# A change to a kernel

A Trainium2 kernel in raw Bass. Each change is traced through the code before it is run; then its result is given, and at the end why.

## The inputs

From the reference program:

~~~python
kernel_name = 'mk_xattn_ffn_d2_seqx_r8_52f7ee'
~~~

The reference program's inputs, by name, type and shape:

~~~text
x: float32 [8, 256, 128]
ctx_1024: float32 [8, 256, 128]
mask_Bx1xSxS2_ik1: int32 [8, 1, 256, 256]
L0_xattn_Wq: float32 [128, 128]
L0_xattn_bq: float32 [128]
L0_xattn_Wk: float32 [128, 128]
L0_xattn_bk: float32 [128]
L0_xattn_Wv: float32 [128, 128]
L0_xattn_bv: float32 [128]
L0_xattn_Wo: float32 [128, 128]
L0_xattn_bo: float32 [128]
L0_ffn_w1: float32 [512, 128]
L0_ffn_conv_w: float32 [512, 1, 3]
L0_ffn_conv_b: float32 [512]
L0_ffn_w2: float32 [128, 512]
L1_xattn_Wq: float32 [128, 128]
L1_xattn_bq: float32 [128]
L1_xattn_Wk: float32 [128, 128]
L1_xattn_bk: float32 [128]
L1_xattn_Wv: float32 [128, 128]
L1_xattn_bv: float32 [128]
L1_xattn_Wo: float32 [128, 128]
L1_xattn_bo: float32 [128]
L1_ffn_router_w: float32 [8, 128]
L1_ffn_fc1_w: float32 [8, 512, 128]
L1_ffn_fc2_w: float32 [8, 128, 512]
~~~

## The kernel

This version passes the check below. Parts that the changes do not touch are left out, as marked.

~~~python
import numpy as np
import concourse.bass as bass
from concourse import mybir
from contextlib import ExitStack
F32 = mybir.dt.float32
F32R = mybir.dt.float32r
BF16 = mybir.dt.bfloat16
I32 = mybir.dt.int32
U32 = mybir.dt.uint32
ALU = mybir.AluOpType
ACT = mybir.ActivationFunctionType
AX = mybir.AxisListType
# ... lines 13 to 71 left out
def build(nc, inp, out, stages=4):
    NB, S, D = inp["x"].shape
# ... lines 74 to 76 left out
    SETS, HPS = 4, 4
    HR = P // HPS
    FF = inp["L0_ffn_w1"].shape[0]
    FC = FF // P
    E, EH, _ = inp["L1_ffn_fc1_w"].shape
# ... lines 82 to 86 left out
    with ExitStack() as ctx:
# ... lines 88 to 91 left out
        ps = ctx.enter_context(nc.psum_tensor("ps", [P, 8, 512], F32))
        BANK_S = (0, 1)
        BANK_T = (2, 3, 4)
        BANK_O = (5, 6)
        BANK_M = 7
# ... lines 97 to 104 left out
        xnT_all = sb("xnT_all", [P, NB, S])
# ... lines 106 to 110 left out
        ffn_raw = raw[:, 8 * D:16 * D].rearrange("p (w c q) -> p w c q", w=2, c=FC)
        wq, wk, wv, wo, bq, bk, bv, bo = ([None, None] for _ in range(8))
        for l in range(2):
            wq[l], wk[l], wv[l], wo[l] = (sb(f"w{n}{l}", [P, D]) for n in "qkvo")
            bq[l], bk[l] = (sb(f"b{n}{l}", [P, 1]) for n in "qk")
            bv[l], bo[l] = sb(f"bv{l}", [P, 1]), sb(f"bo{l}", [P, D])
        bv_wide = sb("bv_wide", [P, 2, P])
        w1T = sb("w1T", [P, FC, P])
        w2T = sb("w2T", [P, FC, D], BF16)
        conv_w = sb("conv_w", [P, FC, 3])
        conv_b = sb("conv_b", [P, FC])
# ... lines 122 to 165 left out
        f_conv = in_fc2T(0).rearrange("p (c t) -> p c t", c=FC)
        f_act = in_fc2T(1).rearrange("p (c t) -> p c t", c=FC)
        f_round = in_fc2T(2).rearrange("p (i h) -> p i h", i=NT)
        f_int = sb("f_int", [P, NT, FF], BF16)
        f_intT = sb("f_intT", [P, NT, FC, P], BF16)
        fa = sb("fa", [P, 4, NT])
        fa_last = sb("fa_last", [P, NT])
# ... lines 173 to 212 left out
                self.v_ps, self.v_sb = s("v_ps"), s("v_sb")
                self.s_ps, self.s_max = s("s_ps"), s("s_max")
                self.m_hi, self.m_split = s("m_hi"), s("m_split")
                self.mT_ps, self.mT_sb = s("mT_ps"), s("mT_sb")
                self.m_in = [s("m_in_half0"), s("m_in_half1")]
                self.t_ps, self.p_sb = s("t_ps"), s("p_sb")
                self.pv = s("pv")
                self.o_sb = s("o_sb")
                self.oT_ps, self.rden, self.o_norm = s("oT_ps"), s("rden"), s("o_norm")
                self.nT_ps, self.nT_sb = s("nT_ps"), s("nT_sb")
                self.y_ps, self.x_new = s("y_ps"), s("x_new")
                if n == "a0":
                    return
                self.k_in, self.k_q = s("mask_in"), s("mask_q")
                self.kT_ps, self.kT_sb = s("maskT_ps"), s("maskT_sb")
                self.r_x, self.r_ps, self.r_log = s("router_x"), s("router_ps"), s("router_logits")
                self.x_hi, self.x_lo = s("x_hi"), s("x_lo")
        ln_pre, ln_a0, ln_f0, ln_a1 = Ln("pre"), Ln("a0"), Ln("f0"), Ln("a1")
        att = [Att("a0"), Att("a1")]
        fa_kept = sem("fa_kept")
        h_ps, h_tap, h_conv, h_act = sem("h_ps"), sem("h_tap"), sem("h_conv"), sem("h_act")
        g_ps, g_stat, g_round, g_int = sem("g_ps"), sem("g_stat"), sem("g_round"), sem("g_int")
        gi_ps, gi_sb, fy_ps, fx_new = sem("gi_ps"), sem("gi_sb"), sem("fy_ps"), sem("fx_new")
        route, r_exp = sem("route"), sem("router_exp")
        fc1_ps, h_sb, y_ps, y_used = sem("fc1_ps"), sem("h_sb"), sem("y_ps"), sem("y_used")
        block = ctx.enter_context(nc.Block())
        def exists(b):
            return not isinstance(b, int) or 0 <= b < NB
        def after(b, k):
            return not isinstance(b, int) or b > k
        def bodies(eng, body, after_first=None):
            for b in range(-2, 2):
                body(b, b % 2)
                if b == -2 and after_first is not None:
                    after_first()
            with eng.Fori(1, NB // 2 - 1) as t:
                body(t * 2, 0)
# ... lines 250 to 259 stand in the diff
            return x_res[:, bass.ds(b * NT, NT), :]
        def x_tile(b, i):
            return x_res[:, bass.ds(b * NT + i, 1), :].rearrange("p o d -> p (o d)")
        def hold(eng, semaphore, value):
            eng.wait_ge(semaphore, value)
            eng.sem_inc(held, 1)
        def minus_ones(eng, r):
            for j in range(HPS):
                last = eng.memset(k_blocks[r][j * HR:j * HR + 2, :, j, :].bitcast(F32), -1.0)
            last.then_inc(stack_zeroed, 1)
        def ln_stats(eng, s, b, produced):
            hold(eng, *produced)
            for i in range(NT):
                last = eng.bn_stats(ln_st[:, i, :], x_tile(b, i))
            last.then_inc(s.st, 1)
            hold(eng, s.st, b + 1)
            for i in range(NT):
                last = eng.bn_aggr(ln_mv[:, i, :], ln_st[:, i, :])
            last.then_inc(s.mv, 1)
        def ln_power(eng, s, b):
            hold(eng, s.mv, b + 1)
            eng.tensor_scalar(ln_ve[:, 0:NT], ln_mv[:, 0:NT, 1], LN_EPS, None, ALU.add).then_inc(s.ve, 1)
            eng.wait_ge(s.ve, b + 1)
            eng.tensor_tensor(ln_rstd[:, 0:NT], ln_ve[:, 0:NT], minus_half[:, 0:NT], ALU.pow).then_inc(s.rstd, 1)
        def ln_apply(eng, s, b, add_bias=None):
            eng.wait_ge(s.rstd, b + 1)
            eng.wait_ge(s.xT, b)
            for i in range(NT):
                last = eng.tensor_scalar(xn[:, i, :], x_tile(b, i), ln_mv[:, i, 0:1], ln_rstd[:, i:i + 1],
                                         ALU.subtract, ALU.mult)
            last.then_inc(s.xn, 1)
            if add_bias is not None:
                eng.wait_ge(s.xn, b + 1)
                eng.tensor_tensor(x_tiles(b), x_tiles(b),
                                  add_bias[:, None, :].to_broadcast([P, NT, D]), ALU.add).then_inc(s.q, 1)
        def quantise_rows(eng, s, b, part):
            if part == 0:
# ... lines 297 to 299 left out
                eng.tensor_scalar(qa[:, :, 1], qa[:, :, 0], QUANT_EPS, 1.0 / 127.0, ALU.max, ALU.mult).then_inc(s.q, 1)
            if part == 1:
# ... lines 302 to 304 left out
                for i in range(NT):
                    last = eng.tensor_scalar(xn[:, i, :], xn[:, i, :], qa[:, i, 2:3], ROUND, ALU.mult, ALU.add)
                last.then_inc(s.q, 1)
            if part == 2:
# ... lines 309 to 311 left out
                for i in range(NT):
                    last = eng.tensor_scalar(xn[:, i, :], xn[:, i, :], ROUND, qa[:, i, 1:2], ALU.subtract, ALU.mult)
# ... lines 314 to 338 left out
        def attention_sync(eng, l):
            a = att[l]
            def body(b, r):
                if exists(b + 2) and (l == 1 or after(b, -2)):
                    if after(b, -2):
# ... lines 344 to 347 left out
                    if l == 1:
                        if after(b, -2):
# ... lines 350 to 357 left out
                if exists(b + 2):
                    eng.wait_ge(a.qk_lo, b + 3)
                    if after(b, -1):
# ... lines 361 to 383 left out
        def _(eng):
# ... lines 385 to 393 left out
            for l in range(2):
# ... lines 395 to 397 left out
                eng.dma_start(bo[l][:, :], inp[f"L{l}_xattn_bo"].partition_broadcast(P)).then_inc(bias_loaded, DMA)
# ... lines 399 to 405 left out
            eng.dma_start(conv_w[:, :, :], inp["L0_ffn_conv_w"].rearrange("(c p) o k -> p (c o) k", p=P)).then_inc(ffn_loaded, DMA)
# ... lines 407 to 412 left out
            if stages >= 4:
# ... lines 414 to 419 left out
                with eng.Fori(0, NG) as g:
# ... lines 421 to 424 left out
            else:
                if stages == 1:
                    eng.wait_ge(ln_a0.xn, NB)
                elif stages == 2:
                    eng.wait_ge(ln_f0.xn, NB)
                    eng.wait_ge(ln_f0.q, NB)
# ... lines 431 to 434 left out
        def attention_gpsimd(eng, l, after_first=None):
            a = att[l]
            s = (ln_a0, ln_a1)[l]
            def body(b, r):
                if l == 1 and exists(b - 2):
                    eng.wait_ge(a.x_hi, b - 1)
                    eng.tensor_tensor(one(xlT_all, b - 2), r_x[:, :], one(xhT_all, b - 2).bitcast(F32),
                                      ALU.subtract).then_inc(a.x_lo, 1)
                if l == 1 and exists(b + 2):
# ... lines 444 to 447 left out
                    eng.tensor_scalar(mask_q[r][:, :, :], mask_in[:, :, :], -MASK_A * MASK_B, 1.0,
                                      ALU.mult, ALU.mult).then_inc(a.k_q, 1)
# ... lines 450 to 459 left out
            def max_parts(b, half):
                eng.wait_ge(a.s_max, b * 16 + half * 8 + 8)
                if after(b, 0):
# ... lines 463 to 465 left out
                eng.tensor_scalar(hi, src, 1.0, 1.0, ALU.mult, ALU.mult).then_inc(a.m_hi, 1)
# ... lines 467 to 470 left out
        def _(eng):
# ... lines 472 to 485 left out
            for half in range(2):
                t = slice(half * NB * NT // 2, (half + 1) * NB * NT // 2)
                eng.wait_ge(ln_pre.mv, half + 1)
                eng.tensor_scalar(ln_ve[:, t], ln_mv[:, t, 1], LN_EPS, None, ALU.add).then_inc(ln_pre.ve, 1)
                eng.wait_ge(ln_pre.ve, half + 1)
                eng.tensor_tensor(ln_rstd[:, t], ln_ve[:, t], minus_half[:, t], ALU.pow).then_inc(ln_pre.rstd, 1)
            def add_output_bias():
                eng.wait_ge(ln_pre.xn, 2)
                eng.wait_ge(bo_new, 2)
                eng.tensor_tensor(x_res[:, :, :], x_res[:, :, :],
                                  bo[0][:, None, :].to_broadcast([P, NB * NT, D]), ALU.add).then_inc(x_biased, 1)
            attention_gpsimd(eng, 0, add_output_bias)
            if stages >= 2:
                with eng.Fori(0, NB) as b:
                    ln_power(eng, ln_f0, b)
            if stages >= 3:
                attention_gpsimd(eng, 1)
        def attention_scalar(eng, l, after_first=None):
            a, at = att[l], AT[l]
            s = (ln_a0, ln_a1)[l]
            def body(b, r):
                for n in range(H):
                    if exists(b):
                        eng.wait_ge(a.t_ps, b * 16 + n + 1)
                        if n % HPS == 0 and (n >= 8 or after(b, 0)):
# ... lines 511 to 513 left out
                    if l == 0 and n == 0 and exists(b - 2):
                        eng.wait_ge(s.xT, b - 1)
                        eng.activation(one(xnT_all, b - 2), ps[:, BANK_M, 0:S], ACT.Copy).then_inc(s.xs, 1)
# ... lines 517 to 539 left out
                    if n == at["a_qk"] and exists(b + 2):
                        eng.wait_ge(a.qk_ps, b + 3)
                        if after(b, -2):
# ... lines 543 to 545 left out
                        eng.activation(qk_sum[:, 0, :], ps[:, BANK_M, 0:S], ACT.Identity, bias=bq[l][:, 0:1])
                        eng.activation(qk_sum[:, 1, :], ps[:, BANK_M, S:2 * S], ACT.Identity,
                                       bias=bk[l][:, 0:1]).then_inc(a.qk_sum, 1)
                    if n == at["a_q_hi"] and exists(b + 2):
                        eng.wait_ge(a.qk_sum, b + 3)
                        if after(b, -2):
                            eng.wait_ge(a.to_dram, (b + 2) * 2 * DMA)
                        high_part(0)
                    if n == at["a_k_hi"] and exists(b + 2):
                        high_part(1).then_inc(a.qk_hi, 1)
                    if n == at["a_out0"] and exists(b):
                        out_copy(b, 0)
                    if n == at["a_max0"] and exists(b + 1):
                        max_copy(b + 1, 0)
                    if l == 1 and n == at["a_mask"] and exists(b + 1):
                        eng.wait_ge(a.kT_ps, b + 2)
                        eng.activation(mask_k[1 - r][:, :, :].rearrange("p k q -> p (k q)"), ps[:, BANK_M, :],
                                       ACT.Copy, scale=-1.0 / MASK_A).then_inc(a.kT_sb, 1)
                    if l == 1 and n == 15 and exists(b - 1):
                        eng.wait_ge(s.xT, b)
                        eng.wait_ge(a.x_lo, b - 1)
                        eng.activation(r_x[:, :], ps[:, BANK_M, 0:S], ACT.Copy).then_inc(a.r_x, 1)
                        eng.activation(one(xhT_all, b - 1), ps[:, BANK_M, 0:S], ACT.Copy).then_inc(a.x_hi, 1)
            def high_part(w):
                return eng.activation(qk_parts[:, 4 * w:4 * w + 2, :], qk_sum[:, w, None, :].to_broadcast([P, 2, S]), ACT.Copy)
            def max_copy(b, half):
                eng.wait_ge(a.mT_ps, b * 2 + half + 1)
                if after(b, 0):
                    eng.wait_ge(a.m_in[half], b * 2 * DMA)
                elif l == 1:
                    eng.wait_ge(att[0].m_in[half], NB * 2 * DMA)
                bank = (BANK_M, BANK_O[0])[half]
                eng.activation(maxT[:, half, :, :].rearrange("p s q -> p (s q)"), ps[0:2 * HPS, bank, :],
                               ACT.Copy).then_inc(a.mT_sb, 1)
            def out_copy(b, half):
                eng.wait_ge(a.pv, b * 4 + 2 * half + 2)
                if after(b, 0):
                    eng.wait_ge(a.oT_ps, b * 2)
                eng.activation(o_raw[:, 2 * half:2 * half + 2, :].rearrange("p s q -> p (s q)"),
# ... lines 585 to 596 stand in the diff
                eng.wait_ge(g_ps, b * NT)
                eng.activation(f_act[:, :, :].rearrange("p c t -> p (c t)"),
                               f_conv[:, :, :].rearrange("p c t -> p (c t)"), ACT.Silu).then_inc(h_act, 1)
            def rounding(b):
                eng.wait_ge(g_stat, b * 5 + 5)
                eng.wait_ge(g_int, b * 2 * NT)
                for i in range(NT):
                    eng.activation(f_round[:, i, :], ps[:, 4 + i, :], ACT.Copy, scale=fa[:, 1, i:i + 1],
                                   bias=ROUND).then_inc(g_round, 1)
            def int_copy(b):
                for i in range(NT):
                    eng.wait_ge(gi_ps, b * NT + i + 1)
                    eng.wait_ge(fy_ps, b)
                    eng.activation(f_intT[:, i, :, :].rearrange("p c t -> p (c t)"),
                                   ps[:, 6, i * 256:(i + 1) * 256].bitcast(BF16), ACT.Copy).then_inc(gi_sb, 1)
# ... lines 612 to 633 stand in the diff
            eng.wait_ge(wT_ps, 1)
            eng.activation(wq[0][:, :], ps[:, BANK_M, 0:D], ACT.Copy, scale=QSCALE)
            for n, w in enumerate((wk, wv, wo)):
                last = eng.activation(w[0][:, :], ps[:, BANK_M, (n + 1) * D:(n + 2) * D], ACT.Copy)
            last.then_inc(wT_sb, 1)
            eng.wait_ge(bias_loaded, 8 * DMA)
            for l in range(2):
                eng.activation(bq[l][:, :], bq[l][:, :], ACT.Copy, scale=QSCALE).then_inc(bq_scaled, 1)
            eng.wait_ge(const_ready, 2)
            for l in range(2):
                eng.activation(bv_wide[:, l, :], zeros[:, 0:P], ACT.Identity, bias=bv[l][:, 0:1]).then_inc(bv_spread, 1)
            def pre_copies(half):
                for g in range(half * NB // 4, (half + 1) * NB // 4):
                    eng.wait_ge(ln_pre.xT, g + 1)
                    eng.activation(xnT_all[:, 2 * g:2 * g + 2, :].rearrange("p b t -> p (b t)"), ps[:, g, :],
                                   ACT.Copy).then_inc(ln_pre.xs, 1)
            def second_half():
                pre_copies(1)
                eng.wait_ge(w1_loaded, 4 * DMA)
                eng.activation(wq[1][:, :], w_raw[:, 4, :], ACT.Copy, scale=QSCALE).then_inc(wT_sb, 1)
            pre_copies(0)
            attention_scalar(eng, 0, second_half)
            if stages >= 2:
                for c in range(FC // 2):
                    eng.wait_ge(f_wT_ps, c + 1)
                eng.activation(w1T[:, :, :].rearrange("p c h -> p (c h)"), ps[:, 0, :], ACT.Copy).then_inc(f_wT_sb, 1)
                eng.activation(w2T[:, :, :].rearrange("p c h -> p (c h)"), ps[:, 1, :], ACT.Copy).then_inc(f_wT_sb, 1)
                eng.wait_ge(f_wT_ps, 3)
                eng.activation(routerT[:, :], ps[:, 2, 0:E], ACT.Copy).then_inc(f_wT_sb, 1)
                eng.wait_ge(f_tern, 8)
                ffn_scalar(eng)
            if stages >= 3:
                attention_scalar(eng, 1)
            if stages >= 4:
                for e in range(E):
                    eng.wait_ge(fc_ps, 2 * e + 1)
                    eng.activation(fc1_hi[:, e, :, :].rearrange("p c h -> p (c h)"), ps[:, 2 * (e % 2), :],
# ... lines 671 to 676 left out
                with eng.Fori(0, NG) as g:
# ... lines 678 to 684 left out
        def attention_vector(eng, l):
            a, at = att[l], AT[l]
            s = (ln_a0, ln_a1)[l]
            def body(b, r):
                for n in range(H):
                    if exists(b + 1):
# ... lines 691 to 694 left out
                        else:
                            hold(eng, a.s_ps, (b + 1) * 16 + n + 1)
                            for i in range(NT):
                                scored = ps[:, BANK_S[n % 2], i * S:(i + 1) * S]
                                last = eng.tensor_tensor_reduce(
                                    out=scored, in0=scored,
                                    in1=mask_q[1 - r][:, i, :], scale=1.0, scalar=-3.0e38, op0=ALU.add, op1=ALU.max,
                                    accum_out=row_max[:, i, n:n + 1])
                            last.then_inc(a.s_max, 1)
                    if n == at["d_norm"] and exists(b - 1):
# ... lines 705 to 710 left out
                        for i in range(NT):
                            eng.wait_ge(a.rden, t * 2 + i + 1)
                            eng.tensor_tensor(o_norm[:, i, :].rearrange("p (h d) -> p h d", d=DH), o_view[i][:, :, 0:DH],
                                              rden[:, i, :, None].to_broadcast([P, H, DH]), ALU.mult).then_inc(a.o_norm, 1)
                    if n == at["d_res"] and exists(b - 1):
# ... lines 716 to 718 left out
                        else:
                            eng.wait_ge(ln_f0.q, b)
                        eng.tensor_tensor(x_tiles(b - 1), ps[:, BANK_O[1], S:2 * S].rearrange("p (i d) -> p i d", i=NT),
                                          x_tiles(b - 1), ALU.add).then_inc(a.x_new, 1)
                        ln_stats(eng, s, b - 1, (a.x_new, b))
                    if n == at["d_ln"] and exists(b - 1):
                        ln_apply(eng, s, b - 1)
# ... lines 726 to 728 left out
        def routing(eng):
            eng.wait_ge(att[1].r_log, NB)
            eng.tensor_reduce(r_max[:, :], r_logit[:, :, :], AX.X, ALU.max).then_inc(route, 1)
            eng.wait_ge(route, 1)
            eng.tensor_tensor(r_logit[:, :, :], r_logit[:, :, :], r_max[:, :, None].to_broadcast([P, NTT, E]),
                              ALU.subtract).then_inc(route, 1)
            eng.wait_ge(r_exp, 1)
            eng.tensor_reduce(r_sum[:, :], r_logit[:, :, :], AX.X, ALU.add).then_inc(route, 1)
            eng.wait_ge(route, 3)
            eng.reciprocal(r_sum[:, :], r_sum[:, :]).then_inc(route, 1)
            eng.wait_ge(route, 4)
            eng.tensor_tensor(r_logit[:, :, :], r_logit[:, :, :], r_sum[:, :, None].to_broadcast([P, NTT, E]),
                              ALU.mult).then_inc(route, 1)
            eng.wait_ge(route, 5)
            for i in range(NTT):
                last = eng.max(r_top[:, i, :], r_logit[:, i, :])
            last.then_inc(route, 1)
            eng.wait_ge(route, 6)
            for i in range(NTT):
                eng.max_index(r_idx[:, i, :], r_top[:, i, :], r_logit[:, i, :])
            eng.tensor_tensor(r_den[:, :], r_top[:, :, 0], r_top[:, :, 1], ALU.add).then_inc(route, 1)
            eng.wait_ge(route, 7)
            eng.tensor_scalar(r_den[:, :], r_den[:, :], 1e-9, None, ALU.max).then_inc(route, 1)
            eng.tensor_copy(r_idf[:, :, :], r_idx[:, :, 0:2])
            eng.wait_ge(route, 8)
            eng.reciprocal(r_den[:, :], r_den[:, :]).then_inc(route, 1)
            eng.wait_ge(route, 9)
            eng.tensor_tensor(r_w[:, :, :], r_top[:, :, 0:2], r_den[:, :, None].to_broadcast([P, NTT, 2]),
                              ALU.mult).then_inc(route, 1)
            eng.wait_ge(route, 10)
            for k in range(2):
                last = eng.tensor_tensor(r_pick[:, k, :, :], iota_e[:, None, :].to_broadcast([P, NTT, E]),
                                         r_idf[:, :, k:k + 1].to_broadcast([P, NTT, E]), ALU.is_equal)
            last.then_inc(route, 1)
            eng.wait_ge(route, 11)
            for k in range(2):
                last = eng.tensor_tensor(r_pick[:, k, :, :], r_pick[:, k, :, :],
                                         r_w[:, :, k:k + 1].to_broadcast([P, NTT, E]), ALU.mult)
            last.then_inc(route, 1)
            eng.wait_ge(route, 12)
# ... lines 769 to 787 stand in the diff
                    last.then_inc(g_stat, 1)
                eng.wait_ge(g_stat, b * 5 + 2)
                if after(b, 0):
                    eng.wait_ge(g_round, b * NT)
                eng.tensor_scalar(fa[:, 3, :], fa[:, 0, :], QUANT_EPS, 1.0 / 127.0, ALU.max, ALU.mult).then_inc(g_stat, 1)
                eng.wait_ge(g_stat, b * 5 + 3)
                if after(b, 0):
                    eng.wait_ge(fa_kept, b)
                eng.reciprocal(fa[:, 1, :], fa[:, 3, :]).then_inc(g_stat, 1)
                eng.tensor_scalar(fa[:, 2, :], fa[:, 3, :], wq_stat[:, 3:4], None, ALU.mult).then_inc(g_stat, 1)
            def quant_clip(b):
                for i in range(NT):
                    eng.wait_ge(g_round, b * NT + i + 1)
                    eng.wait_ge(gi_ps, b * NT)
                    eng.tensor_scalar(f_round[:, i, :], f_round[:, i, :], ROUND, 127.0, ALU.subtract,
                                      ALU.min).then_inc(g_int, 1)
# ... lines 804 to 835 stand in the diff
            def pre_stats(half):
                tiles = range(half * NB * NT // 2, (half + 1) * NB * NT // 2)
                eng.wait_ge(x_loaded[half], DMA)
                for n in tiles:
                    last = eng.bn_stats(ln_st[:, n, :], x_res[:, n, :])
                last.then_inc(ln_pre.st, 1)
                eng.wait_ge(ln_pre.st, half + 1)
                for n in tiles:
                    last = eng.bn_aggr(ln_mv[:, n, :], ln_st[:, n, :])
                last.then_inc(ln_pre.mv, 1)
            def pre_apply(half):
                eng.wait_ge(ln_pre.rstd, half + 1)
                for n in range(half * NB * NT // 2, (half + 1) * NB * NT // 2):
                    last = eng.tensor_scalar(xn_all[:, n, :], x_res[:, n, :], ln_mv[:, n, 0:1], ln_rstd[:, n:n + 1],
                                             ALU.subtract, ALU.mult)
                last.then_inc(ln_pre.xn, 1)
            pre_stats(0)
            pre_stats(1)
            pre_apply(0)
            eng.wait_ge(cast_ready, 2)
            minus_ones(eng, 0)
            pre_apply(1)
            minus_ones(eng, 1)
            eng.wait_ge(const_ready, 3)
            eng.tensor_scalar(neg_mask_eye[:, :], ident[:, :], -MASK_A, None, ALU.mult).then_inc(cast_ready, 1)
            eng.tensor_copy(ident_bf[:, :], ident[:, :])
            for l in range(2):
                eng.wait_ge(bo_ps, l + 1)
                eng.wait_ge(bias_loaded, 8 * DMA)
                eng.tensor_tensor(bo[l][:, :], ps[:, BANK_T[l], 0:D], bo[l][:, :], ALU.add).then_inc(bo_new, 1)
            eng.wait_ge(ffn_loaded, 5 * DMA)
            for w in range(2):
                eng.tensor_reduce(wq_stat[:, w:w + 1], ffn_raw[:, w, :, :], AX.XY, ALU.add,
                                  apply_absolute_value=True).then_inc(f_stat, 1)
            eng.wait_ge(f_mean, 1)
            eng.tensor_scalar(wq_stat[:, 2:4], ps[:, BANK_T[2], 0:2], QUANT_EPS, None, ALU.max).then_inc(f_tern, 1)
            eng.wait_ge(f_tern, 1)
            eng.reciprocal(wq_stat[:, 6:8], wq_stat[:, 2:4]).then_inc(f_tern, 1)
            eng.wait_ge(f_tern, 2)
            for w in range(2):
                eng.tensor_scalar(ffn_raw[:, w, :, :], ffn_raw[:, w, :, :], wq_stat[:, 6 + w:7 + w], ROUND,
                                  ALU.mult, ALU.add).then_inc(f_tern, 1)
# ... lines 878 to 883 left out
            eng.tensor_scalar(conv_w[:, :, :], conv_w[:, :, :], wq_stat[:, 2:3], None, ALU.mult).then_inc(f_tern, 1)
# ... lines 885 to 889 left out
            if stages >= 4:
# ... lines 891 to 897 left out
                with eng.Fori(0, NG) as g:
                    for e in range(E):
# ... lines 900 to 902 left out
                        for i in range(GT):
# ... lines 904 to 906 left out
                            last = eng.scalar_tensor_tensor(out=xt, in0=ps[:, 4 + e % 2, i * P:(i + 1) * P], scalar=wt,
                                                            in1=xt, op0=ALU.mult, op1=ALU.add)
                        last.then_inc(y_used, 1)
        def attention_tensor(eng, l, after_first=None):
            a, at = att[l], AT[l]
            s = (ln_a0, ln_a1)[l]
            src_ln = (ln_pre, ln_f0)[l]
            M = BANK_M
# ... lines 915 to 927 left out
            def scores(b, r, n):
# ... lines 929 to 931 left out
                if n >= 2 or after(b, 0):
                    eng.wait_ge(a.s_max, b * 16 + n - 1)
                bank = BANK_S[n % 2]
                for i in range(NT):
                    mm = eng.matmul(ps[:, bank, i * S:(i + 1) * S], q_stack[r][:, st, i * P:(i + 1) * P],
                                    k_blocks[r][:, st, j, :], start=True, stop=True)
                mm.then_inc(a.s_ps, 1)
            def shifted(b, r, n):
# ... lines 940 to 945 left out
                if n >= 3 or after(b, 0):
# ... lines 947 to 951 left out
                for k in range(NT):
                    mm = eng.matmul(ps[:, bank, k * S:(k + 1) * S], k_blocks[r][:, st, j, k * P:(k + 1) * P],
                                    q_stack[r][:, st, :], start=(l == 0), stop=(l == 0 or k == NT - 1))
                mm.then_inc(a.t_ps, 1)
            def weighted_v(b, r, st):
                eng.wait_ge(a.p_sb, b * 16 + st * HPS + HPS)
                if st == 0:
                    eng.wait_ge(a.v_sb, b + 1)
                    if after(b, 0):
# ... lines 961 to 963 left out
                if st == 2 and (after(b, 0)):
# ... lines 965 to 967 left out
                for k in range(NT):
                    for j in range(HPS):
                        mm = eng.matmul(ps[j * HR:(j + 1) * HR, bank, col:col + S], v_aug[r][:, k, st * HPS + j, :],
                                        probs[:, st % 2, j, k, :], start=(k == 0), stop=(k == NT - 1),
                                        tile_position=(0, j * HR))
                mm.then_inc(a.pv, 1)
            def max_transposes(b, half):
                bank = (M, BANK_O[0])[half]
                eng.wait_ge(a.m_split, b * 2 + half + 1)
                for st in range(2):
                    for i in range(NT):
                        mm = eng.transpose(ps[0:2 * HPS, bank, st * S + i * P:st * S + (i + 1) * P],
                                           max_split[:, i, half, st, :, :].bitcast(F32).rearrange("p m j -> p (m j)"),
                                           ident[:, :])
                mm.then_inc(a.mT_ps, 1)
            def extras(b, r, n):
                if n == at["ctx"] and exists(b + 2):
# ... lines 985 to 991 left out
                    for i in range(NT):
                        mm = eng.transpose(ps[:, M, i * P:(i + 1) * P], ctx_in[:, i, :], ident[:, :])
                    mm.then_inc(a.cT_ps, 1)
                if n == at["max1"] and exists(b):
                    if after(b, 0):
                        eng.wait_ge(a.o_sb, b * 2 - 1)
                    max_transposes(b, 1)
                if n == at["qk"] and exists(b + 2):
                    eng.wait_ge(a.cT_sb, b + 3)
                    if l == 0:
                        eng.wait_ge(src_ln.xs, NB // 2 if after(b, -2) else NB // 4)
                    elif not after(b, -2):
                        eng.wait_ge(src_ln.xs, NB)
                    xT = xnT_all[:, bass.ds(b + 2, 1), :].rearrange("p o t -> p (o t)")
                    eng.matmul(ps[:, M, 0:S], wq[l][:, :], xT, start=True, stop=True)
                    eng.matmul(ps[:, M, S:2 * S], wk[l][:, :], ctxT[r][:, :], start=True, stop=True).then_inc(a.qk_ps, 1)
                if n == at["v"] and exists(b + 1):
# ... lines 1009 to 1012 left out
                    for i in range(NT):
                        mm = eng.matmul(ps[:, M, i * D:(i + 1) * D], ctxT[1 - r][:, i * P:(i + 1) * P], wv[l][:, :],
                                        start=True, stop=True)
                    mm.then_inc(a.v_ps, 1)
                if l == 1 and n == at["mask"] and exists(b + 1):
                    eng.wait_ge(a.k_q, b + 2)
                    eng.wait_ge(a.v_sb, b + 2)
                    for k in range(NT):
                        for i in range(NT):
                            mm = eng.transpose(ps[:, M, k * S + i * P:k * S + (i + 1) * P],
                                               mask_q[1 - r][:, i, k * P:(k + 1) * P], ident[:, :])
                    mm.then_inc(a.kT_ps, 1)
                if n == at["max0"] and exists(b + 1):
                    eng.wait_ge(*((a.v_sb, b + 2) if l == 0 else (a.kT_sb, b + 2)))
                    max_transposes(b + 1, 0)
                if n == at["x"] and exists(b - 1):
                    if exists(b + 1):
                        eng.wait_ge(a.mT_sb, b * 2 + 3)
                    elif exists(b - 2):
                        eng.wait_ge(*((s.xs, b - 1) if l == 0 else (a.r_log, b - 1)))
                    xn_transposes(eng, s, b - 1, M, 0, (s.q, b * 5) if l == 0 else (s.xn, b))
                if l == 1 and n == 15 and exists(b - 1):
                    eng.wait_ge(a.r_x, b)
                    eng.wait_ge(a.x_hi, b)
                    for i in range(NT):
                        mm = eng.matmul(ps[:, M, i * E:(i + 1) * E], r_x[:, i * P:(i + 1) * P], routerT[:, :],
                                        start=True, stop=True)
                    mm.then_inc(a.r_ps, 1)
                output_steps(b, n)
            def output_steps(b, n):
                if not exists(b - 1):
                    return
                if n == at["outT"]:
                    eng.wait_ge(a.o_sb, b * 2)
                    if exists(b):
                        eng.wait_ge(a.mT_sb, b * 2 + 2)
                    for i in range(NT):
                        for st in range(SETS):
                            mm = eng.transpose(ps[:, BANK_O[1 - i], st * P:(st + 1) * P], o_raw[:, st, i * P:(i + 1) * P],
                                               ident[:, :])
                        mm.then_inc(a.oT_ps, 1)
                if n == at["normT"]:
                    eng.wait_ge(a.o_norm, b * 2)
                    for i in range(NT):
                        mm = eng.transpose(ps[:, BANK_O[1], i * P:(i + 1) * P], o_norm[:, i, :], ident[:, :])
                    mm.then_inc(a.nT_ps, 1)
                if n == at["y"]:
                    eng.wait_ge(a.nT_sb, b)
                    for i in range(NT):
                        mm = eng.matmul(ps[:, BANK_O[1], S + i * D:S + (i + 1) * D], o_normT[:, i * P:(i + 1) * P],
                                        wo[l][:, :], start=True, stop=True)
# ... lines 1064 to 1073 stand in the diff
                    eng.wait_ge(g_round, b * NT)
                    for c in range(FC):
                        mm = eng.transpose(ps[:, 4 + i, c * P:(c + 1) * P], f_act[:, c, i * P:(i + 1) * P], ident[:, :])
                    mm.then_inc(g_ps, 1)
            def int_transposes(b):
                for i in range(NT):
                    eng.wait_ge(g_int, b * 2 * NT + NT + i + 1)
                    eng.wait_ge(gi_sb, b * NT + i)
                    bank = ps[:, 6, i * 256:(i + 1) * 256].bitcast(BF16)
                    for c in range(FC):
                        mm = eng.transpose(bank[:, c * P:(c + 1) * P], f_int[:, i, c * P:(c + 1) * P], ident_bf[:, :])
                    mm.then_inc(gi_ps, 1)
            def output(b):
                eng.wait_ge(gi_sb, b * NT + NT)
                eng.wait_ge(ln_f0.xs, b)
                for i in range(NT):
                    for c in range(FC):
                        mm = eng.matmul(ps[:, 7, i * P:(i + 1) * P], f_intT[:, i, c, :], w2T[:, c, :],
                                        start=(c == 0), stop=(c == FC - 1))
# ... lines 1093 to 1114 stand in the diff
            eng.wait_ge(const_ready, 3)
            eng.wait_ge(w_loaded, 4 * DMA)
            for n in range(4):
                mm = eng.transpose(ps[:, BANK_M, n * D:(n + 1) * D], w_raw[:, n, :], ident[:, :])
            mm.then_inc(wT_ps, 1)
            def pre_transposes(half):
                eng.wait_ge(ln_pre.xn, half + 1)
                for g in range(half * NB // 4, (half + 1) * NB // 4):
                    for i in range(2 * NT):
                        mm = eng.transpose(ps[:, g, i * P:(i + 1) * P], xn_all[:, 2 * g * NT + i, :], ident[:, :])
                    mm.then_inc(ln_pre.xT, 1)
            pre_transposes(0)
            eng.wait_ge(wT_sb, 1)
            def small_products():
                pre_transposes(1)
                eng.wait_ge(bv_spread, 2)
                eng.wait_ge(w1_loaded, 4 * DMA)
                eng.wait_ge(ln_pre.xs, NB // 2)
                for l in range(2):
                    eng.matmul(ps[:, BANK_T[l], 0:D], bv_wide[:, l, :], wo[l][:, :], start=True, stop=True).then_inc(bo_ps, 1)
                eng.wait_ge(const_ready, 8)
                eng.wait_ge(f_stat, 2)
                eng.matmul(ps[:, BANK_T[2], 0:2], mean_ones[:, :], wq_stat[:, 0:2], start=True, stop=True).then_inc(f_mean, 1)
            attention_tensor(eng, 0, small_products)
            if stages >= 2:
                eng.wait_ge(f_tern, 7)
                eng.wait_ge(att[0].s_max, NB * 16)
                for w in range(2):
                    for c in range(FC):
                        mm = eng.transpose(ps[:, w, c * P:(c + 1) * P], ffn_raw[:, w, c, :], ident[:, :])
                    mm.then_inc(f_wT_ps, 1)
                eng.transpose(ps[:, 2, 0:E], router_raw[:, :], ident[0:E, 0:E]).then_inc(f_wT_ps, 1)
                eng.wait_ge(f_wT_sb, 3)
                eng.wait_ge(att[0].p_sb, NB * 16)
                eng.wait_ge(att[0].x_new, NB)
                eng.wait_ge(ln_a0.xs, NB)
                ffn_tensor(eng)
            if stages >= 3:
                eng.wait_ge(ln_f0.xs, NB)
                attention_tensor(eng, 1)
            if stages >= 4:
                eng.wait_ge(att[1].x_new, NB)
                for e in range(E):
# ... lines 1158 to 1161 left out
                    for c in range(EC):
                        mm = eng.transpose(ps[:, 2 * (e % 2), c * P:(c + 1) * P], fc_raw[:, e % 2, 0, c * P:(c + 1) * P],
                                           ident[:, :])
                    mm.then_inc(fc_ps, 1)
                    for c in range(EC):
                        mm = eng.transpose(ps[:, 2 * (e % 2) + 1, c * P:(c + 1) * P],
                                           fc_raw[:, e % 2, 1, c * P:(c + 1) * P], ident[:, :])
                    mm.then_inc(fc_ps, 1)
# ... lines 1170 to 1174 left out
                def up(g, e, c):
                    if e > 0 or after(g, 0):
# ... lines 1177 to 1182 left out
                def down(g, e, i):
# ... lines 1184 to 1187 left out
                    for c in range(EC):
                        mm = eng.matmul(ps[:, 4 + e % 2, i * P:(i + 1) * P], hT[:, e % 2, c, i * P:(i + 1) * P],
                                        fc2T[:, e, c, :], start=(c == 0), stop=(c == EC - 1))
                    if i == GT - 1:
                        mm.then_inc(y_ps, 1)
# ... lines 1193 to 1201 left out
                with eng.Fori(1, NG) as g:
                    group(g)
_INPUTS = (
    ["x", "ctx_1024", "mask_Bx1xSxS2_ik1"]
    + [f"L0_xattn_{n}" for n in ("Wq", "bq", "Wk", "bk", "Wv", "bv", "Wo", "bo")]
    + ["L0_ffn_w1", "L0_ffn_conv_w", "L0_ffn_conv_b", "L0_ffn_w2"]
    + [f"L1_xattn_{n}" for n in ("Wq", "bq", "Wk", "bk", "Wv", "bv", "Wo", "bo")]
# ... lines 1209 to 1223 left out
~~~

## The check

Each version is built for the chip and then run in the instruction-level simulator with its race detector on. The run must end, and the outputs must be finite and agree with the reference within bounds. A version can fail by a data race, a semaphore race, a deadlock, NaN or inf, wrong values, a read of memory that it has not written, or a refusal by the build. The simulator fills memory that was never written with NaN and refuses most reads of bytes that still belong to an earlier tile.

## Change 1, to the kernel above

~~~diff
--- before.py
+++ after.py
@@ -250,10 +250,16 @@
                 body(t * 2 + 1, 1)
             for b in range(NB - 2, NB + 2):
                 body(b, b % 2)
-        def batches(eng, step, end, first=0):
-            step(first)
-            with eng.Fori(first + 1, end) as b:
-                step(b)
+        def ffn_steps(eng, step):
+            for b in range(-1, 2):
+                step(b, b % 2)
+            with eng.Fori(1, NB // 2 - 1) as t:
+                step(t * 2, 0)
+                step(t * 2 + 1, 1)
+            for b in range(NB - 2, NB + 1):
+                step(b, b % 2)
+        def hidden_ps(r, c):
+            return ps[:, 2 * r + c // 2, c % 2 * S:c % 2 * S + S]
         def one(t, b):
             return t[:, bass.ds(b, 1)].rearrange("p o f -> p (o f)")
         def x_tiles(b):
@@ -585,12 +591,12 @@
                                ps[:, BANK_O[half], :], ACT.Copy).then_inc(a.o_sb, 1)
             bodies(eng, body, after_first)
         def ffn_scalar(eng):
-            def taps(b):
+            def taps(b, r):
                 for c in range(FC):
-                    eng.wait_ge(h_ps, b * FC + c + 1)
+                    eng.wait_ge(h_ps, b * 2 + c // 2 + 1)
                     if c == 0:
                         eng.wait_ge(h_act, b)
-                    eng.activation(f_conv[:, c, :], ps[:, c, 0:S], ACT.Identity, scale=conv_w[:, c, 1:2],
+                    eng.activation(f_conv[:, c, :], hidden_ps(r, c), ACT.Identity, scale=conv_w[:, c, 1:2],
                                    bias=conv_b[:, c:c + 1]).then_inc(h_tap, 1)
             def silu(b):
                 eng.wait_ge(h_conv, b * 2 * FC + 2 * FC)
@@ -612,22 +618,18 @@
             def xT_copy(b):
                 eng.wait_ge(ln_f0.xT, b + 1)
                 eng.activation(one(xnT_all, b), ps[:, 7, S:2 * S], ACT.Copy).then_inc(ln_f0.xs, 1)
-            taps(0)
-            silu(0)
-            rounding(0)
-            taps(1)
-            silu(1)
-            def step(b):
-                int_copy(b - 1)
-                rounding(b)
-                taps(b + 1)
-                silu(b + 1)
-                xT_copy(b - 1)
-            batches(eng, step, NB - 1, 1)
-            int_copy(NB - 2)
-            rounding(NB - 1)
-            xT_copy(NB - 2)
-            int_copy(NB - 1)
+            def step(b, r):
+                if exists(b + 1):
+                    taps(b + 1, 1 - r)
+                if exists(b - 1):
+                    int_copy(b - 1)
+                if exists(b - 2):
+                    xT_copy(b - 2)
+                if exists(b):
+                    rounding(b)
+                if exists(b + 1):
+                    silu(b + 1)
+            ffn_steps(eng, step)
             xT_copy(NB - 1)
         @block.scalar
         def _(eng):
@@ -769,19 +771,21 @@
             eng.tensor_tensor(w_te[:, :, :], r_pick[:, 0, :, :], r_pick[:, 1, :, :], ALU.add).then_inc(route, 1)
             hold(eng, route, 13)
         def ffn_vector(eng):
-            def conv(b):
+            def conv(b, r):
                 for c in range(FC):
                     eng.wait_ge(h_tap, b * FC + c + 1)
-                    eng.scalar_tensor_tensor(out=f_conv[:, c, 1:S], in0=ps[:, c, 0:S - 1], scalar=conv_w[:, c, 0:1],
+                    eng.scalar_tensor_tensor(out=f_conv[:, c, 1:S], in0=hidden_ps(r, c)[:, 0:S - 1], scalar=conv_w[:, c, 0:1],
                                              in1=f_conv[:, c, 1:S], op0=ALU.mult, op1=ALU.add).then_inc(h_conv, 1)
                 for c in range(FC):
                     eng.wait_ge(h_conv, b * 2 * FC + c + 1)
-                    eng.scalar_tensor_tensor(out=f_conv[:, c, 0:S - 1], in0=ps[:, c, 1:S], scalar=conv_w[:, c, 2:3],
+                    eng.scalar_tensor_tensor(out=f_conv[:, c, 0:S - 1], in0=hidden_ps(r, c)[:, 1:S], scalar=conv_w[:, c, 2:3],
                                              in1=f_conv[:, c, 0:S - 1], op0=ALU.mult, op1=ALU.add).then_inc(h_conv, 1)
+            def keep_factors(b):
+                if after(b, 0):
+                    eng.wait_ge(fx_new, b)
+                eng.wait_ge(g_stat, b * 5 + 5)
+                eng.tensor_copy(fa_last[:, :], fa[:, 2, :]).then_inc(fa_kept, 1)
             def quant_scale(b):
-                if after(b, 0):
-                    eng.wait_ge(fx_new, b - 1)
-                    eng.tensor_copy(fa_last[:, :], fa[:, 2, :]).then_inc(fa_kept, 1)
                 for i in range(NT):
                     eng.wait_ge(g_ps, b * NT + i + 1)
                     last = eng.tensor_reduce(fa[:, 0, i:i + 1], ps[:, 4 + i, :], AX.X, ALU.max, apply_absolute_value=True)
@@ -804,32 +808,28 @@
                 for i in range(NT):
                     eng.wait_ge(g_int, b * 2 * NT + i + 1)
                     eng.tensor_scalar(f_int[:, i, :], f_round[:, i, :], -128.0, None, ALU.max).then_inc(g_int, 1)
-            def residual(b, factors):
+            def residual(b):
                 eng.wait_ge(fy_ps, b + 1)
-                if factors is fa_last:
-                    eng.wait_ge(fa_kept, b + 1)
+                eng.wait_ge(fa_kept, b + 1)
                 for i in range(NT):
                     last = eng.scalar_tensor_tensor(out=x_tile(b, i), in0=ps[:, 7, i * P:(i + 1) * P],
-                                                    scalar=factors[:, i:i + 1], in1=x_tile(b, i), op0=ALU.mult, op1=ALU.add)
+                                                    scalar=fa_last[:, i:i + 1], in1=x_tile(b, i), op0=ALU.mult, op1=ALU.add)
                 last.then_inc(fx_new, 1)
                 ln_stats(eng, ln_f0, b, (fx_new, b + 1))
-            conv(0)
-            quant_scale(0)
-            conv(1)
-            quant_clip(0)
-            def step(b):
-                quant_scale(b)
-                residual(b - 1, fa_last)
-                conv(b + 1)
-                ln_apply(eng, ln_f0, b - 1, bo[1])
-                quant_clip(b)
-            batches(eng, step, NB - 1, 1)
-            quant_scale(NB - 1)
-            residual(NB - 2, fa_last)
-            ln_apply(eng, ln_f0, NB - 2, bo[1])
-            quant_clip(NB - 1)
-            residual(NB - 1, fa[:, 2, :])
-            ln_apply(eng, ln_f0, NB - 1, bo[1])
+            def step(b, r):
+                if exists(b - 1):
+                    keep_factors(b - 1)
+                if exists(b):
+                    quant_scale(b)
+                if exists(b + 1):
+                    conv(b + 1, 1 - r)
+                if exists(b - 1):
+                    residual(b - 1)
+                if exists(b):
+                    quant_clip(b)
+                if exists(b - 1):
+                    ln_apply(eng, ln_f0, b - 1, bo[1])
+            ffn_steps(eng, step)
         @block.vector
         def _(eng):
             eng.memset(k_blocks[0][:, :, :, :].bitcast(F32), 0.0).then_inc(cast_ready, 1)
@@ -1064,10 +1064,13 @@
                     mm.then_inc(a.y_ps, 1)
             bodies(eng, body, after_first)
         def ffn_tensor(eng):
-            def hidden(b):
+            def hidden(b, r):
+                if after(b, 1):
+                    eng.wait_ge(h_conv, (b - 1) * 2 * FC)
                 for c in range(FC):
-                    eng.wait_ge(h_conv, b * 2 * FC)
-                    eng.matmul(ps[:, c, 0:S], w1T[:, c, :], one(xnT_all, b), start=True, stop=True).then_inc(h_ps, 1)
+                    mm = eng.matmul(hidden_ps(r, c), w1T[:, c, :], one(xnT_all, b), start=True, stop=True)
+                    if c % 2 == 1:
+                        mm.then_inc(h_ps, 1)
             def act_transposes(b):
                 eng.wait_ge(h_act, b + 1)
                 for i in range(NT):
@@ -1093,22 +1096,19 @@
                 mm.then_inc(fy_ps, 1)
             def tokens(b):
                 xn_transposes(eng, ln_f0, b, 7, S, (ln_f0.xn, b + 1))
-            hidden(0)
-            act_transposes(0)
-            hidden(1)
-            act_transposes(1)
-            def step(b):
-                int_transposes(b - 1)
-                hidden(b + 1)
-                output(b - 1)
-                tokens(b - 1)
-                act_transposes(b + 1)
-            batches(eng, step, NB - 1, 1)
-            int_transposes(NB - 2)
-            output(NB - 2)
-            tokens(NB - 2)
-            int_transposes(NB - 1)
-            output(NB - 1)
+            hidden(0, 0)
+            def step(b, r):
+                if exists(b - 1):
+                    int_transposes(b - 1)
+                if exists(b - 2):
+                    tokens(b - 2)
+                if exists(b + 2):
+                    hidden(b + 2, r)
+                if exists(b - 1):
+                    output(b - 1)
+                if exists(b + 1):
+                    act_transposes(b + 1)
+            ffn_steps(eng, step)
             tokens(NB - 1)
         @block.tensor
         def _(eng):
~~~

### Trace

1. The hunks in order.
- Hunk 1: `batches` is replaced by `ffn_steps` (b = -1, 0, 1, then a `Fori`, then NB-2..NB); `hidden_ps(r, c)` is bank `2r + c//2`, columns `c%2*S` onward.
- Hunk 2: `taps` waits `h_ps >= 2b + c//2 + 1` and reads `hidden_ps`.
- Hunk 3: the scalar order becomes taps, int_copy, xT_copy(b-2), rounding, silu.
- Hunk 4: `conv` reads `hidden_ps`; the `fa_last` copy moves into `keep_factors`.
- Hunk 5: `residual` always uses `fa_last`; new vector order.
- Hunk 6: `hidden` waits `h_conv >= (b-1)*2*FC` and increments `h_ps` on odd c only.
- Hunk 7: new tensor order, `hidden` two batches ahead.

2. Sizes. `bank = ps[:, 6, i*256:(i+1)*256].bitcast(BF16)` holds 512 bf16 = FC*P, so FC = 4; NT = 2, S = 256. r=0 uses banks 0,1 and r=1 banks 2,3, each 2*256 = 512 columns. The loop covers b = 2..NB-3. Parities: `hidden(b+2, r)` and `taps(b+1, 1-r)` both give batch k the parity k%2; `hidden(0, 0)` matches, and step -1 has r=1 for `hidden(1, 1)`.

3. Matmul against readers. `hidden(k)` gives 2 increments; `taps(k)` c=0,1 wait 2k+1 (bank 2r complete), c=2,3 wait 2k+2. The Trainium skill (PSUM — Partial Sum Buffer) states matmuls complete in program order, so the increment on c=1 covers c=0. `hidden(k)` waits `h_conv >= 8(k-1)`, all of conv(k-2), which itself waited on every `h_tap` of k-2. For k=2 that is 8. The reuse of banks by TensorE is closed. `start=True` for c=1 clears bits, not the data of c=0.

4. ScalarE against VectorE in one bank: is it ordered? Before the change each c had its own bank `ps[:, c, 0:S]`. Now c=0 and c=1 share bank 2r. For batch 0:
- ScalarE: taps c=0 reads bank 0 columns 0:256, `h_tap` = 1; taps c=1 waits only `h_ps >= 1` and reads bank 0 columns 256:512.
- VectorE: conv c=0 waits `h_tap >= b*FC + c + 1` = 1 and reads `hidden_ps(0, 0)[:, 0:S-1]`, bank 0, all 128 partitions.
Taps c=1 has no wait on `h_conv`, and conv c=0 has no wait on `h_tap >= 2`. Both become ready the moment taps c=0 ends. The same holds for c=2,3 in bank 1: conv c=2 waits `h_tap >= 3` while taps c=3 reads bank 1. The same skill page states that any two engines on one bank and quadrant collide, a ScalarE read with a VectorE read included, and at disjoint columns too. In step -1 VectorE runs only `conv(0, 0)` and ScalarE only `taps(0, 0)` then `silu(0)`, so no other wait separates them. In later steps conv(b+1) follows `quant_scale(b)`, which waits on `g_ps` from TensorE, not on taps(b+1). This is an unordered bank conflict, first met at batch 0.

5. Bank 7. ScalarE `xT_copy(b-2)` reads columns 256:512 after `ln_f0.xT >= b-1`. TensorE `output(b-1)` waits `ln_f0.xs >= b-1`, the copy of b-2, so it is ordered after; `residual(b-1)` waits `fy_ps >= b`, hence later still. `tokens(b-2)` waits `xn >= b-1`, after `residual(b-2)` on VectorE via `fx_new`. The body of `xn_transposes` is left out. The write over xT_copy(b-3) follows output(b-2), which waited `xs >= b-2`. Closed. At the tail, `tokens(NB-1)` follows output(NB-1), which waited `xs >= NB-1`.

6. Banks 4,5. `act_transposes(k)` waits `g_round >= 2k`; rounding(k-1) waited `g_stat >= 5(k-1)+5`, after the reduces. `rounding(k)` reads after `g_stat >= 5k+5`, so it does not overlap the VectorE reduce. Unchanged in effect.

7. Bank 6. `int_copy(k)` i=0 waits `gi_ps >= 2k+1`; `int_transposes` i=1 waits `gi_sb >= 2k+1`. These lines are not altered and alternate strictly.

8. `fa` and `fa_last`. `keep_factors(k)` waits `g_stat >= 5k+5`, both last writes of quant_scale(k), and `fx_new >= k`, residual(k-1) done with `fa_last`. `fa_kept` reaches k+1; `residual(k)` waits k+1; `quant_scale(k+1)` waits `fa_kept >= k+1` before writing `fa[:, 1]` and `fa[:, 2]`. For k = NB-1, step NB runs keep then residual. Values are right.

9. `f_conv` and `f_act`. `taps(k)` waits `h_act >= k`, silu(k-1) of the previous step. `silu(k)` waits `h_conv >= 8k+8` and `g_ps >= 2k`. `one(xnT_all, b+2)` is read by hidden before xT_copy of the same batch four steps later, through a chain of waits. No hazard.

10. Deadlock, step b in the middle.
- TensorE int_transposes(b-1) needs quant_clip(b-1), vector step b-1.
- tokens(b-2) needs ln_apply(b-2), vector step b-1.
- hidden(b+2) needs conv(b), vector step b-1.
- output(b-1) needs int_copy(b-1) and xT_copy(b-2), scalar step b, behind taps(b+1), which needs hidden(b+1) of step b-1.
- act_transposes(b+1) needs silu(b+1), which needs conv(b+1) and follows rounding(b).
- VectorE quant_scale(b) needs act_transposes(b), step b-1; rounding(b) waits `g_int >= 4b`, step b-1.
- residual(b-1) needs output(b-1), available as above; quant_clip(b) needs rounding(b) and `gi_ps >= 2b`.
- ln_apply(b-1) waits `xT >= b-1`, tokens(b-2), early in the tensor step, and `rstd` from GpSimd.
Each chain leads back to an earlier step or an earlier item. The `exists` guards fold for integer b; inside the loop b+2 is at most NB-1 and b-2 at least 0. No cycle.

11. Semaphore counts. `h_ps` ends at 2NB, `fa_kept` at NB, each incremented by one engine. `g_stat` keeps 5 per batch, and the new wait at 5k+5 is the value `rounding` already uses. Nothing ambiguous is added.

12. Weighing. Data flow, counts and order of waits hold, so values would be right if the run ended. The one fault in the printed lines is step 4: ScalarE's read of bank 0 columns 256:512 and VectorE's read of bank 0 columns 0:255 have no semaphore between them, from batch 0 on. The uncertainty is whether the detector flags a read against a read. The forecast is a PSUM bank conflict reported as a data race.

Verdict before the run: it fails with a data race (chance of passing: 27 in 100).

### Result

The version failed with a data race.

~~~text
PsumBankConflict: PSUM bank conflict (core 0): DVE READ(ps) and the earlier Activation READ(ps) both use PSUM bank 0, partitions 0-31, and nothing orders them: the earlier instruction is Activation instruction #242 and engine DVE is only synchronized with Activation instructions through #241.
Prior Instruction I-1525 : ACT Activation wait:S[h_ps]>=1 out=[dt.float32@fc2T_set+256:[[4096, 128], [1, 256]]] in=[dt.float32@ps_set+256:[[4096, 128], [1, 256]], dt.float32@conv_b_set+1:[[4, 128], [1, 1]], dt.float32@conv_w_set+4:[[12, 128], [1, 1]], 0] func=ActivationFunctionType.Identity  update:S[h_tap]++1
Current Instruction I-3183 : DVE TensorScalarPtr wait:S[h_tap]>=1 out=[dt.float32@fc2T_set+1:[[4096, 128], [1, 255]]] in=[dt.float32@ps_set:[[4096, 128], [1, 255]], dt.float32@conv_w_set:[[12, 128], [1, 1]], dt.float32@fc2T_set+1:[[4096, 128], [1, 255]]] op0=AluOpType.mult reverse0=False op1=AluOpType.add reverse1=False apply_transpose=False is_tensor_scalar_addr=False is_scalar_tensor_tensor=True is_tensor_tensor_scan=False negate_second_output=False  update:S[h_conv]++1
~~~

## Trying a fix

Step 4 found this fault. I-1525, Activation #242, is taps c=1, reading ps from column 256; I-3183 is conv c=0 on bank 0. Its `h_tap` wait of 1 covers only #241. It must count both taps of the bank, as must c=2 beside c=3.

~~~diff
--- before.py
+++ after.py
@@ -774,5 +774,5 @@
             def conv(b, r):
                 for c in range(FC):
-                    eng.wait_ge(h_tap, b * FC + c + 1)
+                    eng.wait_ge(h_tap, b * FC + c // 2 * 2 + 2)
                     eng.scalar_tensor_tensor(out=f_conv[:, c, 1:S], in0=hidden_ps(r, c)[:, 0:S - 1], scalar=conv_w[:, c, 0:1],
                                              in1=f_conv[:, c, 1:S], op0=ALU.mult, op1=ALU.add).then_inc(h_conv, 1)
~~~

The waits become 4b+2 for c=0,1 and 4b+4 for c=2,3, so both ScalarE reads of a bank end before VectorE enters it. Bank reuse is closed by `h_conv` and `h_ps`. The taps never wait on conv of their own batch, so no cycle appears, and `h_tap` still gains 4 per batch. The remaining risk is a second fault in the reordered steps, in bank 7 or behind left-out lines such as `xn_transposes`. Chance of passing: 86 in 100.

The patched version passed the check.

The run confirms that waits of `4b+2` and `4b+4` remove the reported conflict, and that no second fault shows in the reordered steps; the patched version was not run on a chip. The patch cures the fault. It gives up the overlap of conv c=0 with tap c=1, and of conv c=2 with tap c=3, which sharing a bank rules out. The same line mends both banks. The reordering was tested only together with the rest of the change.

## Why change 1 failed

The rule is in the Trainium skill, PSUM — Partial Sum Buffer: two engines may not access one bank and quadrant at once, read against read and disjoint columns included. Before the change each chunk had its own bank, `ps[:, c, 0:S]`, so a wait for one tap was enough.

A chip would be harmed wherever the two reads overlap: the skill reports `PSUM_COLLISION`, status 1004 and mostly wrong read data (not run).

The trace in hindsight. Step 4 decided it: it named the pair that the message names, in batch 0. The doubt in step 12, whether the detector flags a read against a read, is settled: it does. Two sizes of step 2 are borne out by the message: S = 256 by the 256 columns per tap, and FC = 4 by the 12 = FC*3 elements per partition of `conv_w`. Steps 5 and 10 rested on the left-out body of `xn_transposes` for the waits of `tokens`. The second pair in step 4, c=2 against c=3 in bank 1, is ordered in the patched version, whose wait there is 4 for batch 0.

To carry over. When a change packs two PSUM regions into one bank, recheck every wait between the engines that touch that bank, readers included: each access of one engine must be ordered before or after each access of the other to the same bank and quadrant. Here nothing held the second tap back until conv was done, so the per-region count had to be raised to cover both taps of the bank.
